# A change to a kernel

A Trainium2 kernel in Tile. Each change is traced through the code before it is run; then its result is given, and at the end why.

## The inputs

From the reference program:

~~~python
kernel_name = 'mk_adj_resnorm_d2_adj_512_56dca3'
def setup_inputs(seed: int = 0):
    np.random.seed(seed)
    _w = jnp.asarray
    def _rec_inputs():
        import jax
        import jax.numpy as jnp
        _gk = jax.random.key(seed)
        x = -0.0003929 + 0.9999 * jax.random.normal(jax.random.fold_in(_gk, 1), (64, 256, 512), jnp.float32)
        _a = jax.random.bernoulli(jax.random.fold_in(_gk, 2), 0.03125, (64, 256, 256))
        _a = jnp.logical_or(_a, jnp.swapaxes(_a, -1, -2))
        _a = jnp.logical_or(_a, jnp.eye(256, dtype=bool))
        _af = _a.astype(jnp.float32)
        _af = _af * jax.random.uniform(jax.random.fold_in(_gk, 3), (64, 256, 256), jnp.float32, 0.05, 1)
        adj = _af
        return x, adj
    x, adj = _rec_inputs()
    def _L0_gnn_setup():
        import jax, jax.numpy as jnp
        import numpy as np
        EPS = 1e-06
        key = jax.random.key(seed)
        k1, k2, k3 = jax.random.split(key, 3)
        B, N, F, O = (8, 4096, 512, 512)
        x = jax.random.normal(k1, (B, N, F), dtype=jnp.float32)
        adj = jax.random.uniform(k2, (B, N, N), dtype=jnp.float32)
        W = jax.random.normal(k3, (O, 2 * F), dtype=jnp.float32) * (1.0 / np.sqrt(2 * F))
        return {'x': x, 'adj': adj, 'W': W}
    _L0_gnn_all = _L0_gnn_setup()
    _L0_gnn_in = {k: v for k, v in _L0_gnn_all.items() if k in ('W', )}
    del _L0_gnn_all
    def _L1_gnn_setup():
        import jax, jax.numpy as jnp
        import numpy as np
        EMBED_DIM = 512
        NUM_HEADS = 8
        HEAD_DIM = EMBED_DIM // NUM_HEADS
        SCALE = HEAD_DIM ** (-0.5)
        B, S = (16, 1024)
        key = jax.random.key(seed)
        ks = jax.random.split(key, 12)
        init = lambda k, shape: jax.random.normal(k, shape, dtype=jnp.float32) * EMBED_DIM ** (-0.5)
        return {'x': jax.random.normal(ks[0], (B, S, EMBED_DIM), dtype=jnp.float32), 'adj_matrix': jax.random.uniform(ks[1], (B, S, S), dtype=jnp.float32), 'bond_matrix': jax.random.uniform(ks[2], (B, S, S), dtype=jnp.float32), 'Wq': init(ks[3], (EMBED_DIM, EMBED_DIM)), 'bq': jnp.zeros((EMBED_DIM,), jnp.float32), 'Wk': init(ks[4], (EMBED_DIM, EMBED_DIM)), 'bk': jnp.zeros((EMBED_DIM,), jnp.float32), 'Wv': init(ks[5], (EMBED_DIM, EMBED_DIM)), 'bv': jnp.zeros((EMBED_DIM,), jnp.float32), 'Wo': init(ks[6], (EMBED_DIM, EMBED_DIM)), 'bo': jnp.zeros((EMBED_DIM,), jnp.float32), 'seq_len': S}
    _L1_gnn_all = _L1_gnn_setup()
    _L1_gnn_in = {k: v for k, v in _L1_gnn_all.items() if k in ('Wq', 'bq', 'Wk', 'bk', 'Wv', 'bv', 'Wo', 'bo', )}
    del _L1_gnn_all
    return {
        "x": x,
        "adj": adj,
        "L0_gnn_W": _L0_gnn_in["W"],
        "L1_gnn_Wq": _L1_gnn_in["Wq"],
        "L1_gnn_bq": _L1_gnn_in["bq"],
        "L1_gnn_Wk": _L1_gnn_in["Wk"],
        "L1_gnn_bk": _L1_gnn_in["bk"],
        "L1_gnn_Wv": _L1_gnn_in["Wv"],
        "L1_gnn_bv": _L1_gnn_in["bv"],
        "L1_gnn_Wo": _L1_gnn_in["Wo"],
        "L1_gnn_bo": _L1_gnn_in["bo"],
    }
~~~

## The kernel

This version passes the check below.

~~~python
from contextlib import ExitStack
import concourse.bass as bass
import concourse.tile as tile
from concourse import mybir
from concourse._compat import with_exitstack
F32 = mybir.dt.float32
AF = mybir.ActivationFunctionType
ALU = mybir.AluOpType
AX = mybir.AxisListType
P = 128
LN_EPS = 1e-5
DEG_EPS = 1e-6
@with_exitstack
def kernel_body(
    ctx: ExitStack,
    tc: tile.TileContext,
    x: bass.AP,
    adj: bass.AP,
    w0t: bass.AP,
    wqt: bass.AP,
    bq: bass.AP,
    wkt: bass.AP,
    bk: bass.AP,
    wvt: bass.AP,
    bv: bass.AP,
    wot: bass.AP,
    bo: bass.AP,
    out: bass.AP,
):
    nc = tc.nc
    B, N, F = x.shape
    H = 8
    D = F // H
    NT = N // P
    FC = F // P
    L = 32
    A = P // L
    QSCALE = 2.0 * D ** -0.5
    const = ctx.enter_context(tc.tile_pool(name="const", bufs=1))
    sb = ctx.enter_context(tc.tile_pool(name="sb", bufs=2))
    small = ctx.enter_context(tc.tile_pool(name="small", bufs=6))
    bounce = ctx.enter_context(tc.tile_pool(name="bounce", bufs=2, space=bass.MemoryType.DRAM))
    ps_sc = ctx.enter_context(tc.tile_pool(name="ps_sc", bufs=4, space=bass.MemoryType.PSUM))
    ps_mm = ctx.enter_context(tc.tile_pool(name="ps_mm", bufs=3, space=bass.MemoryType.PSUM))
    ps_pc = ctx.enter_context(tc.tile_pool(name="ps_pc", bufs=1, space=bass.MemoryType.PSUM))
    def token_rows(tile, dram, a):
        rows = dram.rearrange("(a t l) f -> a l t f", a=A, t=NT)
        return tile[a * L : (a + 1) * L], rows[a]
    xs, adjs, zxs = {}, {}, {}
    def load(b):
        if b >= B:
            return
        zxs[b] = sb.tile([P, A, NT, F // A], F32, tag="z", name=f"z_x_{b}", bufs=4)
        for a in range(A):
            nc.sync.dma_start(
                out=zxs[b][a * L : (a + 1) * L].rearrange("m b t k -> m (b t) k"),
                in_=x[b, :, a * P : (a + 1) * P].rearrange("(g m) k -> m g k", m=L),
            )
        adjs[b] = sb.tile([P, NT, N], F32, tag="adj", name=f"adj_{b}", bufs=5)
        xs[b] = sb.tile([P, NT, F], F32, tag="x", name=f"x_{b}", bufs=5)
        for tile_, dram in ((adjs[b], adj[b]), (xs[b], x[b])):
            for a in range(A):
                dst, src = token_rows(tile_, dram, a)
                nc.sync.dma_start(out=dst, in_=src)
    neg_half = const.tile([P, 1], F32, name="neg_half")
    nc.gpsimd.memset(neg_half, -0.5)
    load(0)
    w0 = const.tile([P, FC, 2, F], F32, name="w0")
    wq = const.tile([P, FC, F], F32, name="wq")
    wk = const.tile([P, FC, F], F32, name="wk")
    wv = const.tile([P, FC, F], F32, name="wv")
    wo = const.tile([P, FC, F], F32, name="wo")
    def load_mixed(dst, dram):
        mixed = dram.rearrange("(a c l) o -> a l c o", a=A, c=FC)
        for a in range(A):
            nc.scalar.dma_start(out=dst[a * L : (a + 1) * L], in_=mixed[a])
    load_mixed(w0[:, :, 1], w0t[F:])
    load_mixed(w0[:, :, 0], w0t[:F])
    for dst, dram in ((wq, wqt), (wk, wkt), (wv, wvt)):
        load_mixed(dst, dram)
    nc.scalar.dma_start(out=wo, in_=wot.rearrange("(c p) o -> p c o", p=P))
    bq_sb = const.tile([P, FC], F32, name="bq_sb")
    bk_sb = const.tile([P, FC], F32, name="bk_sb")
    nc.scalar.dma_start(out=bq_sb, in_=bq)
    nc.scalar.dma_start(out=bk_sb, in_=bk)
    bv_sb = const.tile([P, F], F32, name="bv_sb")
    bo_sb = const.tile([P, F], F32, name="bo_sb")
    nc.scalar.dma_start(out=bv_sb, in_=bv.to_broadcast([P, F]))
    nc.scalar.dma_start(out=bo_sb, in_=bo.to_broadcast([P, F]))
    nc.vector.tensor_scalar(bq_sb, bq_sb, QSCALE, None, ALU.mult)
    def layer_norm(dst, src, tag):
        stats = small.tile([P, 6], F32, tag="stats", name=f"stats_{tag}")
        nc.vector.bn_stats(stats, src)
        mv = small.tile([P, 2], F32, tag="mv", name=f"mv_{tag}")
        nc.vector.bn_aggr(mv, stats)
        ve = small.tile([P, 1], F32, tag="ve", name=f"ve_{tag}")
        nc.gpsimd.tensor_scalar(ve, mv[:, 1:2], LN_EPS, None, ALU.add)
        rstd = small.tile([P, 1], F32, tag="rstd", name=f"rstd_{tag}")
        nc.gpsimd.tensor_tensor(rstd, ve, neg_half, ALU.pow)
        nc.vector.tensor_scalar(dst, src, mv[:, 0:1], rstd, ALU.subtract, ALU.mult)
    def transposed(dst, src, tag):
        C = dst.shape[1]
        way = bounce.tile([NT * A, L, A * C * L], F32, tag=f"way{C}", name=f"way_{tag}")
        nc.sync.dma_start(out=way.rearrange("(t b) m k -> (b m) t k", t=NT), in_=src)
        z = sb.tile([P, NT, A, C * L], F32, tag="z", name=f"z_{tag}", bufs=4)
        for a in range(A):
            nc.sync.dma_start(
                out=z[a * L : (a + 1) * L].rearrange("m t b k -> m (t b) k"),
                in_=way[:, :, a * C * L : (a + 1) * C * L].rearrange("g m k -> m g k"),
            )
        nc.vector.transpose(
            dst.rearrange("p c t (b m) -> p (t b) c m", m=L),
            z.rearrange("p t b (c l) -> p (t b) c l", l=L),
        )
    def transposed_s(dst, src, tag):
        _, _, C, R, _ = dst.shape
        z = sb.tile([P, A, C, R, L], F32, tag="z", name=f"z_{tag}", bufs=4)
        nc.vector.transpose(
            z.rearrange("p a c r l -> p r (a c) l"), src.rearrange("p r (k l) -> p r k l", l=L)
        )
        way = bounce.tile([A, L, A, C * R * L], F32, tag="way_s", name=f"way_{tag}", bufs=4)
        nc.sync.dma_start(
            out=way.rearrange("b l a k -> (b l) (a k)"), in_=z.rearrange("p a c r l -> p (a c r l)")
        )
        for a in range(A):
            nc.sync.dma_start(
                out=dst[a * L : (a + 1) * L].rearrange("l b c r m -> l b (c r m)"),
                in_=way[:, :, a].rearrange("b l k -> l b k"),
            )
    xTs, aTs, ybs, x1Ts, qs, ks, vs, sTs, cTs, pcs = {}, {}, {}, {}, {}, {}, {}, {}, {}, {}
    def prepare(b):
        xTs[b] = sb.tile([P, FC, NT, P], F32, tag="xT", name=f"xT_{b}")
        z = zxs.pop(b)
        for t in range(NT):
            nc.vector.transpose(
                xTs[b][:, :, t].rearrange("p c (b m) -> p b c m", m=L),
                z[:, :, t].rearrange("p b (c l) -> p b c l", l=L),
            )
        deg = small.tile([P, NT], F32, tag="deg", name=f"deg_{b}")
        nc.vector.tensor_reduce(deg, adjs[b], AX.X, ALU.add)
        nc.vector.tensor_scalar(deg, deg, DEG_EPS, None, ALU.max)
        rdeg = small.tile([P, NT], F32, tag="rdeg", name=f"rdeg_{b}")
        nc.vector.reciprocal(rdeg, deg)
        an = sb.tile([P, NT, N], F32, tag="an", name=f"an_{b}")
        for t in range(NT):
            nc.vector.tensor_scalar(an[:, t], adjs[b][:, t], rdeg[:, t : t + 1], None, ALU.mult)
        aTs[b] = sb.tile([P, NT, NT, P], F32, tag="aT", name=f"aT_{b}")
        transposed(aTs[b], an, f"a_{b}")
    def neighbours(b):
        ybs[b] = sb.tile([P, NT, F], F32, tag="yb", name=f"yb_{b}")
        for t in range(NT):
            ps = ps_mm.tile([P, F], F32, tag="mm", name=f"py_{b}_{t}")
            for c in range(FC):
                nc.tensor.matmul(
                    ps, lhsT=xTs[b][:, c, t], rhs=w0[:, c, 1], start=(c == 0), stop=(c == FC - 1)
                )
            nc.scalar.copy(ybs[b][:, t], ps)
    def own(b):
        pos = []
        for t in range(NT):
            ps = ps_mm.tile([P, F], F32, tag="mm", name=f"po_{b}_{t}")
            for c in range(FC):
                nc.tensor.matmul(ps, lhsT=xTs[b][:, c, t], rhs=w0[:, c, 0], start=(c == 0), stop=False)
            pos.append(ps)
        del xTs[b]
        return pos
    def layer0(b, pos):
        aT, yb = aTs.pop(b), ybs.pop(b)
        x1 = xs[b]
        for t in range(NT):
            for j in range(NT):
                nc.tensor.matmul(
                    pos[t], lhsT=aT[:, j, t], rhs=yb[:, j], start=False, stop=(j == NT - 1)
                )
            h = sb.tile([P, F], F32, tag="h", name=f"h0_{b}_{t}", bufs=3)
            nc.vector.scalar_tensor_tensor(h, pos[t], 0.0, x1[:, t], ALU.max, ALU.add)
            layer_norm(x1[:, t], h, f"0_{b}_{t}")
        x1Ts[b] = sb.tile([P, FC, NT, P], F32, tag="x1T", name=f"x1T_{b}", bufs=1)
        transposed(x1Ts[b], x1, f"x1_{b}")
        for t in range(NT):
            nc.gpsimd.tensor_tensor(x1[:, t], x1[:, t], bo_sb, ALU.add)
    def queries_keys(b):
        qs[b] = sb.tile([P, FC, N], F32, tag="qT", name=f"qT_{b}")
        ks[b] = sb.tile([P, FC, N], F32, tag="kT", name=f"kT_{b}")
        x1T = x1Ts[b]
        for fc in range(FC):
            ps = ps_mm.tile([P, 2, N], F32, tag="mm", name=f"pq_{b}_{fc}")
            for j, w in enumerate((wq, wk)):
                for c in range(FC):
                    nc.tensor.matmul(
                        ps[:, j],
                        lhsT=w[:, c, fc * P : (fc + 1) * P],
                        rhs=x1T[:, c],
                        start=(c == 0),
                        stop=(c == FC - 1),
                    )
            for j, (dst, bias, scale) in enumerate(((qs[b], bq_sb, QSCALE), (ks[b], bk_sb, 1.0))):
                nc.scalar.activation(
                    dst[:, fc], ps[:, j], AF.Identity, bias=bias[:, fc : fc + 1], scale=scale
                )
    def values(b):
        vs[b] = sb.tile([P, NT, F], F32, tag="v", name=f"v_{b}")
        x1T = x1Ts.pop(b)
        for t in range(NT):
            ps = ps_mm.tile([P, F], F32, tag="mm", name=f"pv_{b}_{t}")
            for c in range(FC):
                nc.tensor.matmul(
                    ps, lhsT=x1T[:, c, t], rhs=wv[:, c], start=(c == 0), stop=(c == FC - 1)
                )
            nc.vector.tensor_tensor(vs[b][:, t], ps, bv_sb, ALU.add)
    def attend(b, hps):
        qT, kT, aj = qs[b], ks[b], adjs[b]
        scs = {
            (hp, j): ps_sc.tile([P, NT, N], F32, tag="sc", name=f"sc_{b}_{hp}_{j}")
            for hp in hps
            for j in range(2)
        }
        for hp in hps:
            for t in range(NT):
                for j in range(2):
                    d = slice(j * D, (j + 1) * D)
                    nc.tensor.matmul(
                        scs[hp, j][:, t],
                        lhsT=qT[d, hp, t * P : (t + 1) * P],
                        rhs=kT[d, hp].rearrange("d (t b m) -> d b t m", t=NT, m=L),
                        start=True,
                        stop=True,
                    )
        for hp in hps:
            s = sb.tile([P, 2, NT, N], F32, tag="s", name=f"s_{b}_{hp}", bufs=3)
            for j in range(2):
                nc.vector.tensor_tensor(s[:, j], scs[hp, j], aj, ALU.mult)
            nmax = small.tile([P, 2, NT], F32, tag="nmax", name=f"nmax_{b}_{hp}")
            nc.vector.tensor_reduce(nmax, s, AX.X, ALU.max, negate=True)
            total = small.tile([P, 2, NT], F32, tag="total", name=f"total_{b}_{hp}")
            for j in range(2):
                for t in range(NT):
                    nc.scalar.activation(
                        s[:, j, t],
                        s[:, j, t],
                        AF.Exp,
                        bias=nmax[:, j, t : t + 1],
                        accum_out=total[:, j, t : t + 1],
                    )
            rtotal = small.tile([P, 2, NT], F32, tag="rtotal", name=f"rtotal_{b}_{hp}")
            nc.vector.reciprocal(rtotal, total)
            for j in range(2):
                for t in range(NT):
                    nc.vector.tensor_scalar(
                        s[:, j, t], s[:, j, t], rtotal[:, j, t : t + 1], None, ALU.mult
                    )
            sTs[b, hp] = sb.tile([P, A, NT, 2 * NT, L], F32, tag="sT", name=f"sT_{b}_{hp}", bufs=4)
            transposed_s(sTs[b, hp], s.rearrange("p j t k -> p (j t) k"), f"s_{b}_{hp}")
    def context(b, hps):
        if b not in cTs:
            cTs[b] = sb.tile([P, FC, N], F32, tag="ctxT", name=f"ctxT_{b}")
        ps = ps_pc.tile([P, len(hps), N], F32, tag="pc", name=f"pc_{b}_{hps[0]}")
        for n, hp in enumerate(hps):
            sT = sTs.pop((b, hp))
            for c in range(NT):
                for j in range(2):
                    h = 2 * hp + j
                    nc.tensor.matmul(
                        ps[j * D : (j + 1) * D, n],
                        lhsT=vs[b][:, c, h * D : (h + 1) * D],
                        rhs=sT[:, :, c, j * NT : (j + 1) * NT].rearrange("p b t m -> p t b m"),
                        start=(c == 0),
                        stop=(c == NT - 1),
                    )
        nc.scalar.copy(cTs[b][:, hps[0] : hps[-1] + 1], ps)
    def project(b):
        cT, x1 = cTs.pop(b), xs.pop(b)
        o = sb.tile([P, NT, F], F32, tag="o", name=f"o_{b}")
        for t in range(NT):
            ps = ps_mm.tile([P, F], F32, tag="mm", name=f"po1_{b}_{t}")
            for c in range(FC):
                nc.tensor.matmul(
                    ps,
                    lhsT=cT[:, c, t * P : (t + 1) * P],
                    rhs=wo[:, c],
                    start=(c == 0),
                    stop=(c == FC - 1),
                )
            h = sb.tile([P, F], F32, tag="h", name=f"h1_{b}_{t}", bufs=3)
            nc.vector.tensor_tensor(h, ps, x1[:, t], ALU.add)
            layer_norm(o[:, t], h, f"1_{b}_{t}")
        for a in range(A):
            src, dst = token_rows(o, out[b], a)
            nc.sync.dma_start(out=dst, in_=src)
    FIRST, SECOND = (0, 1), (2, 3)
    def iteration(i):
        load(i + 4)
        if 0 <= i < B:
            attend(i, FIRST)
        if 0 <= i + 2 < B:
            neighbours(i + 2)
        if 0 <= i < B:
            attend(i, SECOND)
        if 0 <= i + 2 < B:
            layer0(i + 2, own(i + 2))
        if 0 <= i + 3 < B:
            prepare(i + 3)
        if 0 <= i - 1 < B:
            project(i - 1)
        if 0 <= i < B:
            context(i, FIRST)
        if 0 <= i + 1 < B:
            queries_keys(i + 1)
        if 0 <= i < B:
            context(i, SECOND)
            adjs.pop(i)
        if 0 <= i + 1 < B:
            values(i + 1)
    with tc.manual_schedule(engines={mybir.EngineType.PE}):
        for i in range(-3, B + 1):
            iteration(i)
def kernel(
    x, adj, L0_gnn_W, L1_gnn_Wq, L1_gnn_bq, L1_gnn_Wk, L1_gnn_bk, L1_gnn_Wv, L1_gnn_bv, L1_gnn_Wo, L1_gnn_bo
):
    import numpy as np
    import concourse.bacc as bacc
    from concourse.bass_utils import run_bass_kernel_spmd
    given = {
        "x": x,
        "adj": adj,
        "w0t": np.asarray(L0_gnn_W).T,
        "wqt": np.asarray(L1_gnn_Wq).T,
        "bq": np.asarray(L1_gnn_bq).reshape(-1, P).T,
        "wkt": np.asarray(L1_gnn_Wk).T,
        "bk": np.asarray(L1_gnn_bk).reshape(-1, P).T,
        "wvt": np.asarray(L1_gnn_Wv).T,
        "bv": np.asarray(L1_gnn_bv).reshape(1, -1),
        "wot": np.asarray(L1_gnn_Wo).T,
        "bo": np.asarray(L1_gnn_bo).reshape(1, -1),
    }
    nc = bacc.Bacc("TRN2", target_bir_lowering=False, num_devices=1)
    arrays, args = {}, []
    for name, a in given.items():
        a = np.ascontiguousarray(a)
        arrays[f"in_{name}_dram"] = a
        args.append(
            nc.dram_tensor(f"in_{name}_dram", a.shape, mybir.dt.from_np(a.dtype), kind="ExternalInput").ap()
        )
    out = nc.dram_tensor("out_dram", x.shape, F32, kind="ExternalOutput").ap()
    with tile.TileContext(nc) as tc:
        kernel_body(tc, *args, out)
    r = run_bass_kernel_spmd(nc, [arrays], core_ids=[0])
    return r.results[0]["out_dram"]
~~~

## The check

Each version is built for the chip and then run in the instruction-level simulator with its race detector on. The run must end, and the outputs must be finite and agree with the reference within bounds. A version can fail by a data race, a semaphore race, a deadlock, NaN or inf, wrong values, a read of memory that it has not written, or a refusal by the build. The simulator fills memory that was never written with NaN and refuses most reads of bytes that still belong to an earlier tile. Tile gives a tile its slot at its first write; tiles of one tag take their slots in the order in which the code first writes them, while other ready work may be reordered; a deadlock over slots is found when the kernel is built.

## Change 1, to the kernel above

~~~diff
--- before.py
+++ after.py
@@ -33,61 +33,96 @@
     D = F // H
     NT = N // P
     FC = F // P
+    G = F // 2
     L = 32
     A = P // L
     QSCALE = 2.0 * D ** -0.5
     const = ctx.enter_context(tc.tile_pool(name="const", bufs=1))
-    sb = ctx.enter_context(tc.tile_pool(name="sb", bufs=2))
+    sb = ctx.enter_context(tc.tile_pool(name="sb", bufs=1))
     small = ctx.enter_context(tc.tile_pool(name="small", bufs=6))
     bounce = ctx.enter_context(tc.tile_pool(name="bounce", bufs=2, space=bass.MemoryType.DRAM))
-    ps_sc = ctx.enter_context(tc.tile_pool(name="ps_sc", bufs=4, space=bass.MemoryType.PSUM))
-    ps_mm = ctx.enter_context(tc.tile_pool(name="ps_mm", bufs=3, space=bass.MemoryType.PSUM))
-    ps_pc = ctx.enter_context(tc.tile_pool(name="ps_pc", bufs=1, space=bass.MemoryType.PSUM))
+    banks = ctx.enter_context(tc.tile_pool(name="banks", bufs=8, space=bass.MemoryType.PSUM))
+    def bank(name):
+        return banks.tile([P, F], F32, tag="ps", name=name)
     def token_rows(tile, dram, a):
         rows = dram.rearrange("(a t l) f -> a l t f", a=A, t=NT)
         return tile[a * L : (a + 1) * L], rows[a]
     xs, adjs, zxs = {}, {}, {}
-    def load(b):
+    def load_turned(b):
         if b >= B:
             return
-        zxs[b] = sb.tile([P, A, NT, F // A], F32, tag="z", name=f"z_x_{b}", bufs=4)
+        zxs[b] = sb.tile([P, A, NT, F // A], F32, tag="z", name=f"z_x_{b}", bufs=3)
         for a in range(A):
             nc.sync.dma_start(
                 out=zxs[b][a * L : (a + 1) * L].rearrange("m b t k -> m (b t) k"),
                 in_=x[b, :, a * P : (a + 1) * P].rearrange("(g m) k -> m g k", m=L),
             )
-        adjs[b] = sb.tile([P, NT, N], F32, tag="adj", name=f"adj_{b}", bufs=5)
-        xs[b] = sb.tile([P, NT, F], F32, tag="x", name=f"x_{b}", bufs=5)
-        for tile_, dram in ((adjs[b], adj[b]), (xs[b], x[b])):
-            for a in range(A):
-                dst, src = token_rows(tile_, dram, a)
-                nc.sync.dma_start(out=dst, in_=src)
+    def load_rows(tiles, dram, b, tag):
+        if b >= B:
+            return
+        tiles[b] = sb.tile([P, NT, dram.shape[2]], F32, tag=tag, name=f"{tag}_{b}", bufs=4)
+        for a in range(A):
+            dst, src = token_rows(tiles[b], dram[b], a)
+            nc.sync.dma_start(out=dst, in_=src)
     neg_half = const.tile([P, 1], F32, name="neg_half")
     nc.gpsimd.memset(neg_half, -0.5)
-    load(0)
-    w0 = const.tile([P, FC, 2, F], F32, name="w0")
-    wq = const.tile([P, FC, F], F32, name="wq")
-    wk = const.tile([P, FC, F], F32, name="wk")
-    wv = const.tile([P, FC, F], F32, name="wv")
-    wo = const.tile([P, FC, F], F32, name="wo")
-    def load_mixed(dst, dram):
-        mixed = dram.rearrange("(a c l) o -> a l c o", a=A, c=FC)
-        for a in range(A):
-            nc.scalar.dma_start(out=dst[a * L : (a + 1) * L], in_=mixed[a])
-    load_mixed(w0[:, :, 1], w0t[F:])
-    load_mixed(w0[:, :, 0], w0t[:F])
-    for dst, dram in ((wq, wqt), (wk, wkt), (wv, wvt)):
-        load_mixed(dst, dram)
-    nc.scalar.dma_start(out=wo, in_=wot.rearrange("(c p) o -> p c o", p=P))
-    bq_sb = const.tile([P, FC], F32, name="bq_sb")
-    bk_sb = const.tile([P, FC], F32, name="bk_sb")
-    nc.scalar.dma_start(out=bq_sb, in_=bq)
-    nc.scalar.dma_start(out=bk_sb, in_=bk)
-    bv_sb = const.tile([P, F], F32, name="bv_sb")
+    B11, B21, B22, T1, T2, T3, T4 = range(7)
+    w0 = const.tile([P, 7, 2, 2, G], F32, name="w0")
+    wqk = const.tile([P, 7, 2, 2, G], F32, name="wqk")
+    wv = const.tile([P, 7, 2, G], F32, name="wv")
+    wo = const.tile([P, 7, 2, G], F32, name="wo")
+    def load_blocks(queue, dst, dram, swapped=False, natural=False):
+        for blk, kh, nh in ((B11, 0, 0), (T3, 0, 1), (B21, 1, 0), (B22, 1, 1)):
+            nh ^= swapped
+            cols = dram[:, nh * G : (nh + 1) * G]
+            if natural:
+                rows = cols.rearrange("(c p) o -> p c o", p=P)
+                queue.dma_start(out=dst(slice(None), blk), in_=rows[:, 2 * kh : 2 * kh + 2])
+                continue
+            rows = cols.rearrange("(a c l) o -> a l c o", a=A, c=FC)
+            for a in range(A):
+                queue.dma_start(
+                    out=dst(slice(a * L, (a + 1) * L), blk), in_=rows[a, :, 2 * kh : 2 * kh + 2]
+                )
+    def sum_blocks(engine, w):
+        for dst, a, b in ((T1, T3, B11), (T2, B22, T1), (T3, B22, T3), (T4, B21, T2)):
+            engine.tensor_tensor(w[:, dst], w[:, a], w[:, b], ALU.subtract)
+    load_turned(0)
+    load_blocks(nc.scalar, lambda p, k: w0[p, k, :, 1], w0t[F:])
+    load_blocks(nc.scalar, lambda p, k: w0[p, k, :, 0], w0t[:F])
+    load_rows(adjs, adj, 0, "adj")
+    load_rows(xs, x, 0, "x")
+    load_blocks(nc.scalar, lambda p, k: wqk[p, k, :, 0], wqt, swapped=True)
+    load_blocks(nc.scalar, lambda p, k: wqk[p, k, :, 1], wkt, swapped=True)
+    load_blocks(nc.scalar, lambda p, k: wv[p, k], wvt)
+    load_blocks(nc.scalar, lambda p, k: wo[p, k], wot, natural=True)
+    bqk = const.tile([P, 2, FC], F32, name="bqk")
+    nc.scalar.dma_start(out=bqk[:, 0], in_=bq)
+    nc.scalar.dma_start(out=bqk[:, 1], in_=bk)
+    bvT = const.tile([P, FC], F32, name="bvT")
+    nc.scalar.dma_start(out=bvT, in_=bv.rearrange("o (c p) -> p (o c)", p=P))
     bo_sb = const.tile([P, F], F32, name="bo_sb")
-    nc.scalar.dma_start(out=bv_sb, in_=bv.to_broadcast([P, F]))
     nc.scalar.dma_start(out=bo_sb, in_=bo.to_broadcast([P, F]))
-    nc.vector.tensor_scalar(bq_sb, bq_sb, QSCALE, None, ALU.mult)
+    sum_blocks(nc.vector, w0.rearrange("p k c m o -> p k (c m o)"))
+    nc.vector.tensor_scalar(bqk[:, 0], bqk[:, 0], QSCALE, None, ALU.mult)
+    for k in (B11, T3, B21, B22):
+        nc.vector.tensor_scalar(wqk[:, k, :, 0], wqk[:, k, :, 0], QSCALE, None, ALU.mult)
+    sum_blocks(nc.vector, wqk.rearrange("p k c m o -> p k (c m o)"))
+    sum_blocks(nc.gpsimd, wv.rearrange("p k c o -> p k (c o)"))
+    bv_all = sb.tile([P, FC, P], F32, tag="h", name="bv_all", bufs=4)
+    nc.vector.tensor_copy(bv_all, bvT.unsqueeze(2).to_broadcast([P, FC, P]))
+    ps = bank("p_bv")
+    for n, blocks in enumerate(((B11, B21), (T3, B22))):
+        for c in range(FC):
+            nc.tensor.matmul(
+                ps[:, n * G : (n + 1) * G],
+                lhsT=bv_all[:, c],
+                rhs=wo[:, blocks[c // 2], c % 2],
+                start=(c == 0),
+                stop=(c == FC - 1),
+            )
+    nc.vector.tensor_tensor(bo_sb, ps, bo_sb, ALU.add)
+    sum_blocks(nc.gpsimd, wo.rearrange("p k c o -> p k (c o)"))
     def layer_norm(dst, src, tag):
         stats = small.tile([P, 6], F32, tag="stats", name=f"stats_{tag}")
         nc.vector.bn_stats(stats, src)
@@ -102,7 +137,7 @@
         C = dst.shape[1]
         way = bounce.tile([NT * A, L, A * C * L], F32, tag=f"way{C}", name=f"way_{tag}")
         nc.sync.dma_start(out=way.rearrange("(t b) m k -> (b m) t k", t=NT), in_=src)
-        z = sb.tile([P, NT, A, C * L], F32, tag="z", name=f"z_{tag}", bufs=4)
+        z = sb.tile([P, NT, A, C * L], F32, tag="z", name=f"z_{tag}", bufs=3)
         for a in range(A):
             nc.sync.dma_start(
                 out=z[a * L : (a + 1) * L].rearrange("m t b k -> m (t b) k"),
@@ -114,7 +149,7 @@
         )
     def transposed_s(dst, src, tag):
         _, _, C, R, _ = dst.shape
-        z = sb.tile([P, A, C, R, L], F32, tag="z", name=f"z_{tag}", bufs=4)
+        z = sb.tile([P, A, C, R, L], F32, tag="z", name=f"z_{tag}", bufs=3)
         nc.vector.transpose(
             z.rearrange("p a c r l -> p r (a c) l"), src.rearrange("p r (k l) -> p r k l", l=L)
         )
@@ -127,102 +162,188 @@
                 out=dst[a * L : (a + 1) * L].rearrange("l b c r m -> l b (c r m)"),
                 in_=way[:, :, a].rearrange("b l k -> l b k"),
             )
-    xTs, aTs, ybs, x1Ts, qs, ks, vs, sTs, cTs, pcs = {}, {}, {}, {}, {}, {}, {}, {}, {}, {}
+    def token_sums(src, tag):
+        def block(t, kh):
+            return src[:, 2 * kh : 2 * kh + 2, t]
+        sums = sb.tile([P, 4, 2, P], F32, tag="sums", name=f"sums_{tag}", bufs=2)
+        s1, s2, s3, s4 = (sums[:, k] for k in range(4))
+        nc.gpsimd.tensor_tensor(s1, block(1, 0), block(1, 1), ALU.add)
+        nc.gpsimd.tensor_tensor(s2, s1, block(0, 0), ALU.subtract)
+        nc.gpsimd.tensor_tensor(s3, block(0, 0), block(1, 0), ALU.subtract)
+        nc.gpsimd.tensor_tensor(s4, block(0, 1), s2, ALU.subtract)
+        return {1: block(0, 0), 2: block(0, 1), 3: s4, 4: block(1, 1), 5: s1, 6: s2, 7: s3}
+    WEIGHTS = {1: B11, 2: B21, 3: B22, 4: T4, 5: T1, 6: T2, 7: T3}
+    def winograd(multiply, keep, join, last, psums):
+        pa, pb, pc = psums
+        multiply(5, pc, True)
+        m5 = keep(5, pc, 1, 1)
+        yield
+        multiply(1, pa, True)
+        m1 = keep(1, pa, 0, 0)
+        yield
+        multiply(3, pc, False)
+        yield
+        multiply(6, pa, False)
+        u2 = keep(2, pa, 0, 1)
+        yield
+        join(0, 1, pc, u2)
+        multiply(2, pb, True)
+        join(0, 0, pb, m1)
+        yield
+        multiply(7, pa, False)
+        join(1, 1, pa, m5)
+        yield
+        multiply(4, pa, False)
+        last(pa)
+        yield
+    def together(*works):
+        works = [w for w in works if w is not None]
+        while works:
+            works = [w for w in works if next(w, works) is not works]
+    xTs, aTs, x1Ts, qks, vs, sTs, cTs = {}, {}, {}, {}, {}, {}, {}
+    xSs, x1Ss, cSs = {}, {}, {}
     def prepare(b):
-        xTs[b] = sb.tile([P, FC, NT, P], F32, tag="xT", name=f"xT_{b}")
+        xT = sb.tile([P, FC, NT, P], F32, tag="xT", name=f"xT_{b}")
         z = zxs.pop(b)
         for t in range(NT):
             nc.vector.transpose(
-                xTs[b][:, :, t].rearrange("p c (b m) -> p b c m", m=L),
+                xT[:, :, t].rearrange("p c (b m) -> p b c m", m=L),
                 z[:, :, t].rearrange("p b (c l) -> p b c l", l=L),
             )
+        xSs[b] = token_sums(xT, f"x_{b}")
         deg = small.tile([P, NT], F32, tag="deg", name=f"deg_{b}")
         nc.vector.tensor_reduce(deg, adjs[b], AX.X, ALU.add)
         nc.vector.tensor_scalar(deg, deg, DEG_EPS, None, ALU.max)
         rdeg = small.tile([P, NT], F32, tag="rdeg", name=f"rdeg_{b}")
         nc.vector.reciprocal(rdeg, deg)
-        an = sb.tile([P, NT, N], F32, tag="an", name=f"an_{b}")
+        an = sb.tile([P, NT, N], F32, tag="h", name=f"an_{b}", bufs=4)
         for t in range(NT):
             nc.vector.tensor_scalar(an[:, t], adjs[b][:, t], rdeg[:, t : t + 1], None, ALU.mult)
         aTs[b] = sb.tile([P, NT, NT, P], F32, tag="aT", name=f"aT_{b}")
         transposed(aTs[b], an, f"a_{b}")
-    def neighbours(b):
-        ybs[b] = sb.tile([P, NT, F], F32, tag="yb", name=f"yb_{b}")
+    def kept(k, b, what, shape):
+        big = len(shape) > 2
+        return sb.tile(shape, F32, tag=f"m{k}_{'big' if big else 'small'}", name=f"m{k}_{what}_{b}")
+    oys = {}
+    def project0(b):
+        left = xSs.pop(b)
+        oy = sb.tile([P, 2, NT, F], F32, tag="oy", name=f"oy_{b}")
+        oys[b] = oy
+        pc, pa, pb = (bank(f"p0{s}_{b}").rearrange("p (m o) -> p m o", m=2) for s in "cab")
+        def multiply(k, ps, start):
+            for c in range(2):
+                nc.tensor.matmul(
+                    ps,
+                    lhsT=left[k][:, c],
+                    rhs=w0[:, WEIGHTS[k], c],
+                    start=start and c == 0,
+                    stop=True,
+                    skip_group_check=True,
+                )
+        def keep(k, ps, t, n):
+            m = kept(k, b, "0", [P, 2, G])
+            nc.scalar.copy(m, ps)
+            return m
+        def part(t, n):
+            return oy[:, :, t, n * G : (n + 1) * G]
+        def join(t, n, ps, m):
+            nc.vector.tensor_tensor(part(t, n), ps, m, ALU.add)
+        def last(ps):
+            nc.scalar.copy(part(1, 0), ps)
+        return winograd(multiply, keep, join, last, (pa, pb, pc))
+    def layer0(b):
+        aT, oy, x1 = aTs.pop(b), oys.pop(b), xs[b]
         for t in range(NT):
-            ps = ps_mm.tile([P, F], F32, tag="mm", name=f"py_{b}_{t}")
-            for c in range(FC):
-                nc.tensor.matmul(
-                    ps, lhsT=xTs[b][:, c, t], rhs=w0[:, c, 1], start=(c == 0), stop=(c == FC - 1)
-                )
-            nc.scalar.copy(ybs[b][:, t], ps)
-    def own(b):
-        pos = []
-        for t in range(NT):
-            ps = ps_mm.tile([P, F], F32, tag="mm", name=f"po_{b}_{t}")
-            for c in range(FC):
-                nc.tensor.matmul(ps, lhsT=xTs[b][:, c, t], rhs=w0[:, c, 0], start=(c == 0), stop=False)
-            pos.append(ps)
-        del xTs[b]
-        return pos
-    def layer0(b, pos):
-        aT, yb = aTs.pop(b), ybs.pop(b)
-        x1 = xs[b]
-        for t in range(NT):
+            ps = bank(f"pm_{b}_{t}")
             for j in range(NT):
                 nc.tensor.matmul(
-                    pos[t], lhsT=aT[:, j, t], rhs=yb[:, j], start=False, stop=(j == NT - 1)
+                    ps, lhsT=aT[:, j, t], rhs=oy[:, 1, j], start=(j == 0), stop=(j == NT - 1)
                 )
-            h = sb.tile([P, F], F32, tag="h", name=f"h0_{b}_{t}", bufs=3)
-            nc.vector.scalar_tensor_tensor(h, pos[t], 0.0, x1[:, t], ALU.max, ALU.add)
+            h = oy[:, 0, t]
+            nc.vector.tensor_tensor(h, ps, h, ALU.add)
+            nc.vector.scalar_tensor_tensor(h, h, 0.0, x1[:, t], ALU.max, ALU.add)
             layer_norm(x1[:, t], h, f"0_{b}_{t}")
-        x1Ts[b] = sb.tile([P, FC, NT, P], F32, tag="x1T", name=f"x1T_{b}", bufs=1)
-        transposed(x1Ts[b], x1, f"x1_{b}")
+        x1T = sb.tile([P, FC, NT, P], F32, tag="x1T", name=f"x1T_{b}")
+        transposed(x1T, x1, f"x1_{b}")
         for t in range(NT):
             nc.gpsimd.tensor_tensor(x1[:, t], x1[:, t], bo_sb, ALU.add)
+        x1Ss[b] = token_sums(x1T, f"x1_{b}")
     def queries_keys(b):
-        qs[b] = sb.tile([P, FC, N], F32, tag="qT", name=f"qT_{b}")
-        ks[b] = sb.tile([P, FC, N], F32, tag="kT", name=f"kT_{b}")
-        x1T = x1Ts[b]
-        for fc in range(FC):
-            ps = ps_mm.tile([P, 2, N], F32, tag="mm", name=f"pq_{b}_{fc}")
-            for j, w in enumerate((wq, wk)):
-                for c in range(FC):
-                    nc.tensor.matmul(
-                        ps[:, j],
-                        lhsT=w[:, c, fc * P : (fc + 1) * P],
-                        rhs=x1T[:, c],
-                        start=(c == 0),
-                        stop=(c == FC - 1),
+        left = x1Ss[b]
+        qk = sb.tile([P, 2, FC, N], F32, tag="qk", name=f"qk_{b}")
+        qks[b] = qk
+        pc, pa, pb = (bank(f"pq{s}_{b}").rearrange("p (m j q) -> p m j q", m=2, j=2) for s in "cab")
+        def multiply(k, ps, start):
+            for m in range(2):
+                for j in range(2):
+                    for c in range(2):
+                        nc.tensor.matmul(
+                            ps[:, m, j],
+                            lhsT=wqk[:, WEIGHTS[k], c, m, j * P : (j + 1) * P],
+                            rhs=left[k][:, c],
+                            start=start and m == j == c == 0,
+                            stop=True,
+                            skip_group_check=True,
+                        )
+        def biased(dst, ps, n):
+            for m in range(2):
+                for j in range(2):
+                    c = 2 * (1 - n) + j
+                    nc.scalar.activation(
+                        dst[:, m, j], ps[:, m, j], AF.Identity, bias=bqk[:, m, c : c + 1]
                     )
-            for j, (dst, bias, scale) in enumerate(((qs[b], bq_sb, QSCALE), (ks[b], bk_sb, 1.0))):
-                nc.scalar.activation(
-                    dst[:, fc], ps[:, j], AF.Identity, bias=bias[:, fc : fc + 1], scale=scale
+        def keep(k, ps, t, n):
+            m = kept(k, b, "q", [P, 2, G]).rearrange("p m (j q) -> p m j q", j=2)
+            biased(m, ps, n)
+            return m
+        def part(t, n):
+            return qk[:, :, 2 * (1 - n) : 2 * (1 - n) + 2, t * P : (t + 1) * P]
+        def join(t, n, ps, m):
+            nc.vector.tensor_tensor(part(t, n), ps, m, ALU.add)
+        def last(ps):
+            biased(part(1, 0), ps, 0)
+        return winograd(multiply, keep, join, last, (pa, pb, pc))
+    def thirds(what, b):
+        pc, pa, pb = (bank(f"{what}{s}_{b}")[:, :G] for s in "cab")
+        return pa, pb, pc
+    def right_weights(left, w):
+        def multiply(k, ps, start):
+            for c in range(2):
+                nc.tensor.matmul(
+                    ps,
+                    lhsT=left[k][:, c],
+                    rhs=w[:, WEIGHTS[k], c],
+                    start=start and c == 0,
+                    stop=True,
+                    skip_group_check=True,
                 )
+        return multiply
     def values(b):
-        vs[b] = sb.tile([P, NT, F], F32, tag="v", name=f"v_{b}")
-        x1T = x1Ts.pop(b)
-        for t in range(NT):
-            ps = ps_mm.tile([P, F], F32, tag="mm", name=f"pv_{b}_{t}")
-            for c in range(FC):
-                nc.tensor.matmul(
-                    ps, lhsT=x1T[:, c, t], rhs=wv[:, c], start=(c == 0), stop=(c == FC - 1)
-                )
-            nc.vector.tensor_tensor(vs[b][:, t], ps, bv_sb, ALU.add)
+        left = x1Ss.pop(b)
+        v = sb.tile([P, NT, F], F32, tag="v", name=f"v_{b}")
+        vs[b] = v
+        def keep(k, ps, t, n):
+            m = kept(k, b, "v", [P, G])
+            nc.scalar.copy(m, ps)
+            return m
+        def part(t, n):
+            return v[:, t, n * G : (n + 1) * G]
+        def join(t, n, ps, m):
+            nc.vector.tensor_tensor(part(t, n), ps, m, ALU.add)
+        def last(ps):
+            nc.scalar.copy(part(1, 0), ps)
+        return winograd(right_weights(left, wv), keep, join, last, thirds("pv", b))
     def attend(b, hps):
-        qT, kT, aj = qs[b], ks[b], adjs[b]
-        scs = {
-            (hp, j): ps_sc.tile([P, NT, N], F32, tag="sc", name=f"sc_{b}_{hp}_{j}")
-            for hp in hps
-            for j in range(2)
-        }
+        qk, aj = qks[b], adjs[b]
+        scs = {(hp, j): bank(f"sc_{b}_{hp}_{j}").rearrange("p (t k) -> p t k", t=NT) for hp in hps for j in range(2)}
         for hp in hps:
             for t in range(NT):
                 for j in range(2):
                     d = slice(j * D, (j + 1) * D)
                     nc.tensor.matmul(
                         scs[hp, j][:, t],
-                        lhsT=qT[d, hp, t * P : (t + 1) * P],
-                        rhs=kT[d, hp].rearrange("d (t b m) -> d b t m", t=NT, m=L),
+                        lhsT=qk[d, 0, hp, t * P : (t + 1) * P],
+                        rhs=qk[d, 1, hp].rearrange("d (t b m) -> d b t m", t=NT, m=L),
                         start=True,
                         stop=True,
                     )
@@ -249,12 +370,12 @@
                     nc.vector.tensor_scalar(
                         s[:, j, t], s[:, j, t], rtotal[:, j, t : t + 1], None, ALU.mult
                     )
-            sTs[b, hp] = sb.tile([P, A, NT, 2 * NT, L], F32, tag="sT", name=f"sT_{b}_{hp}", bufs=4)
+            sTs[b, hp] = sb.tile([P, A, NT, 2 * NT, L], F32, tag="sT", name=f"sT_{b}_{hp}", bufs=3)
             transposed_s(sTs[b, hp], s.rearrange("p j t k -> p (j t) k"), f"s_{b}_{hp}")
     def context(b, hps):
         if b not in cTs:
-            cTs[b] = sb.tile([P, FC, N], F32, tag="ctxT", name=f"ctxT_{b}")
-        ps = ps_pc.tile([P, len(hps), N], F32, tag="pc", name=f"pc_{b}_{hps[0]}")
+            cTs[b] = sb.tile([P, FC, NT, P], F32, tag="ctxT", name=f"ctxT_{b}")
+        ps = bank(f"pc_{b}_{hps[0]}").rearrange("p (n q) -> p n q", n=len(hps))
         for n, hp in enumerate(hps):
             sT = sTs.pop((b, hp))
             for c in range(NT):
@@ -267,50 +388,63 @@
                         start=(c == 0),
                         stop=(c == NT - 1),
                     )
-        nc.scalar.copy(cTs[b][:, hps[0] : hps[-1] + 1], ps)
-    def project(b):
-        cT, x1 = cTs.pop(b), xs.pop(b)
-        o = sb.tile([P, NT, F], F32, tag="o", name=f"o_{b}")
-        for t in range(NT):
-            ps = ps_mm.tile([P, F], F32, tag="mm", name=f"po1_{b}_{t}")
-            for c in range(FC):
-                nc.tensor.matmul(
-                    ps,
-                    lhsT=cT[:, c, t * P : (t + 1) * P],
-                    rhs=wo[:, c],
-                    start=(c == 0),
-                    stop=(c == FC - 1),
-                )
-            h = sb.tile([P, F], F32, tag="h", name=f"h1_{b}_{t}", bufs=3)
-            nc.vector.tensor_tensor(h, ps, x1[:, t], ALU.add)
-            layer_norm(o[:, t], h, f"1_{b}_{t}")
-        for a in range(A):
-            src, dst = token_rows(o, out[b], a)
-            nc.sync.dma_start(out=dst, in_=src)
+        nc.scalar.copy(
+            cTs[b][:, hps[0] : hps[-1] + 1].rearrange("p n t q -> p n (t q)"), ps
+        )
+        if hps[-1] == FC - 1:
+            cSs[b] = token_sums(cTs[b], f"c_{b}")
+    hs = {}
+    def project1(b):
+        cTs.pop(b)
+        left, x1 = cSs.pop(b), xs[b]
+        hs[b] = [sb.tile([P, F], F32, tag="h", name=f"h1_{b}_{t}", bufs=4) for t in range(NT)]
+        def rest(t, n):
+            return x1[:, t, n * G : (n + 1) * G]
+        def part(t, n):
+            return hs[b][t][:, n * G : (n + 1) * G]
+        def keep(k, ps, t, n):
+            m = kept(k, b, "o", [P, G])
+            nc.vector.tensor_tensor(m, ps, rest(t, n), ALU.add)
+            return m
+        def join(t, n, ps, m):
+            nc.vector.tensor_tensor(part(t, n), ps, m, ALU.add)
+        def last(ps):
+            nc.vector.tensor_tensor(part(1, 0), ps, rest(1, 0), ALU.add)
+        return winograd(right_weights(left, wo), keep, join, last, thirds("po", b))
+    def finish(b):
+        xs.pop(b)
+        for t, h in enumerate(hs.pop(b)):
+            layer_norm(h, h, f"1_{b}_{t}")
+            for a in range(A):
+                rows = out[b].rearrange("(a t l) f -> a t l f", a=A, t=NT)
+                nc.sync.dma_start(out=rows[a, t], in_=h[a * L : (a + 1) * L])
     FIRST, SECOND = (0, 1), (2, 3)
     def iteration(i):
-        load(i + 4)
+        if i + 4 > 0:
+            load_turned(i + 4)
         if 0 <= i < B:
             attend(i, FIRST)
-        if 0 <= i + 2 < B:
-            neighbours(i + 2)
+        two, end = 0 <= i + 2 < B, 0 <= i - 1 < B
+        together(project0(i + 2) if two else None, project1(i - 1) if end else None)
+        if end:
+            finish(i - 1)
+        if i + 3 > 0:
+            load_rows(xs, x, i + 3, "x")
         if 0 <= i < B:
             attend(i, SECOND)
-        if 0 <= i + 2 < B:
-            layer0(i + 2, own(i + 2))
+            adjs.pop(i)
+        if two:
+            layer0(i + 2)
+        if i + 4 > 0:
+            load_rows(adjs, adj, i + 4, "adj")
         if 0 <= i + 3 < B:
             prepare(i + 3)
-        if 0 <= i - 1 < B:
-            project(i - 1)
         if 0 <= i < B:
             context(i, FIRST)
         if 0 <= i + 1 < B:
-            queries_keys(i + 1)
+            together(queries_keys(i + 1), values(i + 1))
         if 0 <= i < B:
             context(i, SECOND)
-            adjs.pop(i)
-        if 0 <= i + 1 < B:
-            values(i + 1)
     with tc.manual_schedule(engines={mybir.EngineType.PE}):
         for i in range(-3, B + 1):
             iteration(i)
~~~

### Trace

1. The diff in order.
 - Pools: `sb` default bufs 2→1; three PSUM pools become `banks`, 8 slots, tag "ps".
 - Loads: `load` splits into `load_turned` (z, bufs 3) and `load_rows` (adj and x, bufs 4).
 - Weights: `w0`, `wqk`, `wv`, `wo` hold 7 blocks each, filled by `load_blocks` and `sum_blocks`. `bqk` and `bvT` are new, and `bv` is folded into `bo_sb` through `p_bv`.
 - `transposed`, `transposed_s`: z bufs 3.
 - New `token_sums` (tag "sums", bufs 2), `winograd`, `together`.
 - `prepare`: `an` moves to tag "h"; `xSs` is made.
 - `project0` replaces `neighbours` and `own`; `layer0`, `queries_keys`, `values`, `project1`, `finish` are rewritten. `sT` has bufs 3, and `ctxT` becomes [P, FC, NT, P].
 - `iteration` is reordered; `together` interleaves two multiplications.

2. Is the algebra right? Slot T3 first holds B12. `sum_blocks` gives T1=B12-B11, T2=B22-T1, T3=B22-B12, T4=B21-T2. The token sums are S1=A21+A22, S2=S1-A11, S3=A11-A21, S4=A12-S2. In `winograd`, pc=M5 and then +M3; pa=M1, then +M6, +M7, +M4; pb=M2. The joins give C12=M5+M3+(M1+M6), C11=M2+M1, C22=(M1+M6+M7)+M5, C21=M1+M6+M7+M4. These are the Winograd identities with the sign carried by T4. The bias or residual enters once per quarter: `keep(5, pc, 1, 1)`, `keep(1, pa, 0, 0)`, `keep(2, pa, 0, 1)`, and `last` for (1,0). Closed.

3. Do the operands index the same features? `load_blocks` takes `rows[a, :, 2 * kh : 2 * kh + 2]`, shape [32, 2, 256], into `w0[p, k, :, 1]`, also [32, 2, 256]. `block(t, kh)` takes the same two c chunks. For q and k, `swapped=True` puts feature half 1 at n=0, and both `c = 2 * (1 - n) + j` and `part` undo it. `wo` uses `natural=True`, matching ctxT's chunk hp and partition p. `bvT` is a 4-byte strided load; the DMA page describes that as one descriptor per element, which is slow but not refused. Softmax rows sum to 1, so moving bv through wo into `bo_sb` is exact in value. `p_bv` reads T3 as B12 before `sum_blocks(nc.gpsimd, wo...)`, which follows it in the code. Closed.

4. Do the written-bits survive? The Trainium skill's PSUM page says a first matmul clears the bits of the whole bank in the quadrants it writes, and a later matmul overwrites where a bit is clear and adds where it is set. In `queries_keys` only `m == j == c == 0` has start, so the other three column blocks overwrite on c=0 and add on c=1; M3 then adds. Each of pa, pb, pc has its own bank. `p_bv` starts n=1 only after n=0 has finished. Closed.

5. Engine legality: `token_sums` runs on gpsimd with SBUF operands only. The joins read one PSUM operand and one SBUF operand on vector. `join` in `queries_keys` has three free dims, 2×2×128. No fault is visible.

6. Does SBUF fit? Bytes per partition.
 - const: 28672+28672+14336+14336+2048, plus three small tiles at 32 each = 88160.
 - sb: z 12288, adj 8192, x 16384, h 8192, sums 8192, xT 4096, aT 2048, m big 6144, m small 3072, oy 8192, x1T 4096, qk 8192, v 4096, s 12288, sT 12288, ctxT 4096 = 121856.
 - small: 9 tags × 6 × 32 = 1728.

 The total is 211744 against about 208 KiB, so it fits by about 1,100 bytes. PSUM is exactly 8 banks. Closed, with little margin.

7. Do banks deadlock? In one iteration the order begins with 4 score banks, then pc, pc, pa, pa, pb, pb. The two pb can take score banks freed by `nc.vector.tensor_tensor(s[:, j], scs[hp, j], aj, ALU.mult)`, which needs no later matmul. Taken alone, the bank tag closes.

8. Do the row tags close? Before `load_rows(xs, x, i + 3, "x")`, `finish(i - 1)` has ended x(i-1), so x(i)..x(i+3) fill 4 slots. adj(i) ends with `attend(i, SECOND)` before adj(i+4) loads. Tag "h" carries one `an` and two h1 per iteration over 4 slots. The big and small m tags keep the interleaved pairs apart. Closed.

9. Does "sums" with bufs=2 hold what must live at once? The code order of its tiles in iteration i is: `layer0(i + 2)` writes x1(i+2), `prepare(i + 3)` writes x(i+3), `context(i, SECOND)` writes c(i) through `if hps[-1] == FC - 1`. The readers are:
 - x(b): `project0(b)`, at iteration b-2.
 - x1(b): `queries_keys(b)` and `values(b)`, at iteration b-1.
 - c(b): `project1(b)`, at iteration b+1.

 First trips. Iteration -3 writes x(0). Iteration -2 runs `project0(0)`, which frees x(0), then writes x1(0) and x(1). Iteration -1 runs `project0(1)`, freeing x(1); x1(1) takes that slot. x(2) waits for `queries_keys(0)` and `values(0)` of the same iteration, and no matmul before those needs x(2). There is no c tile yet, so two slots suffice.

10. Iteration 0 starts with x1(1) and x(2) live. `project0(2)` frees x(2), and x1(2) takes its slot. `queries_keys(1)` and `values(1)` free x1(1), and x(3) takes its slot. Then `context(0, SECOND)` asks for c(0), the third tile. Both slots hold x1(2) and x(3), whose readers all lie in iteration 1.

11. Can either be freed before c(0) is needed? PE keeps the code order under `tc.manual_schedule(engines={mybir.EngineType.PE})`. In iteration 1, `together(project0(3), project1(0))` takes one step of each per round: M5 of project0(3), M5 of project1(0), M1 of project0(3), and so on. M5 of project1(0) reads `left[5]`, which is s1 of c(0). x(3) is last read by M7 of project0(3) (`multiply(7, pa, False)`, s3), five rounds later on the same PE order. x1(2) is last read in `queries_keys(2)` and `values(2)`, later still.

 So c(0) waits for a slot, the slot waits for a later matmul, and that matmul stands behind one that reads c(0).

12. Could another order of first writes escape? Tiles of one tag are first written in code order, so c(0) cannot overtake x(3) or x1(2). Nor can it help to delay those two, because c(0) stands behind them. Gpsimd or vector reordering frees nothing, since both holders are released only by matmuls. The shared `bufs=2` in `sums = sb.tile([P, 4, 2, P], F32, tag="sums", ...)` leaves three live tiles for two slots.

13. Forecast: arithmetic, PSUM bits, banks and space all close, space narrowly. The "sums" cycle is reached on every schedule at the turn from iteration 0 to iteration 1. It is a deadlock over slots, which should be found when the kernel is built, before any value is computed.

Verdict before the run: it deadlocks (chance of passing: 4 in 100).

### Result

The version deadlocked.

~~~text
DeadlockException: Deadlock detected!
Tile x_4_1107 (needed by I-1108, InstDMACopy from kernel.py::66) is waiting for a slot of tag 'x' of pool 'sb' (bufs=4); all of that tag's slots are held by x_0_117, x_1_284, x_2_396, x_3_680.
Tile xT_4_1223 (needed by I-1224, InstStreamTranspose from kernel.py::209) is waiting for a slot of tag 'xT' of pool 'sb' (bufs=1); all of that tag's slots are held by xT_3_796.
Tile v_1_836 (needed by I-911, InstTensorTensor from kernel.py::332) is waiting for a slot of tag 'v' of pool 'sb' (bufs=1); all of that tag's slots are held by v_0_479.
Tile adj_5_1218 (needed by I-1219, InstDMACopy from kernel.py::66) is waiting for a slot of tag 'adj' of pool 'sb' (bufs=4); all of that tag's slots are held by adj_1_221, adj_2_333, adj_3_445, adj_4_791.
Tile x1T_2_775 (needed by I-783, InstStreamTranspose from kernel.py::146) is waiting for a slot of tag 'x1T' of pool 'sb' (bufs=1); all of that tag's slots are held by x1T_1_429.
If the tiles on a line above must be live at the same time, raise bufs= for their tag or give some of them another tag.
  line 479, in kernel: with tile.TileContext(nc) as tc:
~~~

## Trying a fix

`v_1_836`, needed by `TensorTensor` I-911, waits for `v_0_479`: `sb` went to `bufs=1`, and `v` sets no own count. `values(1)` now runs before `context(0, SECOND)`, the last reader of v_0. Its `join(1, 1, pa, m5)` needs v_1 and must read `pa` before `multiply(4, pa, False)` adds there; PE order puts that M4 ahead of the context that frees v_0. x1T_2 waits behind values(1); x_4, adj_5 and xT_4 wait for later work. Step 11's "sums" cycle lies behind this.

Another v slot costs 4096 bytes, with about 1,100 left. So both contexts must precede values, and "sums" must live shorter: x1 sums made in `queries_keys`, c sums in `project1`. Moving only the context would leave x, x1 and c sums sharing two slots.

~~~diff
--- before.py
+++ after.py
@@ -268,7 +268,7 @@
         for t in range(NT):
             nc.gpsimd.tensor_tensor(x1[:, t], x1[:, t], bo_sb, ALU.add)
-        x1Ss[b] = token_sums(x1T, f"x1_{b}")
+        x1Ts[b] = x1T
     def queries_keys(b):
-        left = x1Ss[b]
+        left = x1Ss[b] = token_sums(x1Ts.pop(b), f"x1_{b}")
         qk = sb.tile([P, 2, FC, N], F32, tag="qk", name=f"qk_{b}")
         qks[b] = qk
@@ -392,10 +392,7 @@
             cTs[b][:, hps[0] : hps[-1] + 1].rearrange("p n t q -> p n (t q)"), ps
         )
-        if hps[-1] == FC - 1:
-            cSs[b] = token_sums(cTs[b], f"c_{b}")
     hs = {}
     def project1(b):
-        cTs.pop(b)
-        left, x1 = cSs.pop(b), xs[b]
+        left, x1 = token_sums(cTs.pop(b), f"c_{b}"), xs[b]
         hs[b] = [sb.tile([P, F], F32, tag="h", name=f"h1_{b}_{t}", bufs=4) for t in range(NT)]
         def rest(t, n):
@@ -442,8 +439,7 @@
         if 0 <= i < B:
             context(i, FIRST)
+            context(i, SECOND)
         if 0 <= i + 1 < B:
             together(queries_keys(i + 1), values(i + 1))
-        if 0 <= i < B:
-            context(i, SECOND)
     with tc.manual_schedule(engines={mybir.EngineType.PE}):
         for i in range(-3, B + 1):
~~~

Both readers of v_0 now precede values(1). "sums" is written in the order x(i+3), x1(i+1), c(i): x1(i+1) ends with values(i+1), before c(i) is asked for, so two slots suffice. sT(i,3) waits only for context(i, FIRST). The space total stays 211744 bytes, about 1,100 below the limit. The main risks are another slot cycle among the tight z tiles, the narrow space margin, and values that no run has yet compared. Chance of passing: 74 in 100.

The patched version passed the check.

The pass confirms that the patch cures the fault with `v` still at one slot; the patched version was not run on a chip. No run tested the two "sums" moves alone. "So both contexts must precede values" is too strong: freeing the missing bytes, about 3,000, elsewhere for a second `v` slot would, by the code, end the `v` cycle too. Given up: `queries_keys` and `values` can no longer go ahead of `context(i, SECOND)` on PE, an order that `queries_keys` did not need.

## Why change 1 failed

The deciding rule, from the code and the message: one slot cannot hold two tiles when the old tile's last reader is queued behind work that needs the new one. Before the change, `values` came after `context(i, SECOND)` and `v` had two slots; either was enough. The same rule, from the code, condemns "sums": three live tiles, two slots, and no release before the third is read.

On a chip. The build stops while the instructions are being ordered, so no program exists and nothing reaches a chip.

The trace in hindsight. The trace reached the outcome by a wrong cause: steps 10 to 13 blame "sums", a tag the message does not list. No step traced tag `v`; step 6 counted its single 4096-byte slot only for space.

Step 10 is false in "x1(2) takes its slot": `x1T_2` was still waiting, so `token_sums` for it had not run. The same step's "x(3) takes its slot" and "Both slots hold x1(2) and x(3)" are false with it: tiles of one tag are first written in code order, with x(3) behind x1(2). Step 13 is false in "reached on every schedule": PE stops before `context(0, SECOND)`, so c(0) is never asked for. Step 10's "Then `context(0, SECOND)` asks for c(0)" is false for the same reason.

The "sums" reasoning, three live tiles for two slots, holds from the code as a second, later fault; no run showed it. The patched version keeps two slots and shortens the lifetimes instead. The space total recounts to 211744.

To carry over. When a change cuts slots, adds a tag or moves a producer ahead of the previous item's last consumer on a fixed PE order, count the live tiles of every tag concerned, whether its `bufs` is its own or the pool's default, and follow PSUM reuse from the tile's writers to the matmuls that wait for them.
